# A change to a kernel

A Trainium2 kernel in raw Bass. Each change is traced through the code before it is run; then its result is given, and at the end why.

## The kernel

This version passes the check below.

~~~python
import concourse.bass as bass
from concourse import mybir
from contextlib import ExitStack
P = 128
SEQ = 256
HALF = 4
TILES = 2 * HALF
HW = HALF * P
GW = TILES * P
EPS = 1e-5
def sandwich(nc, x, A_param, B_vec, C_vec, D_vec, W_proj, b_proj, gamma, beta, W_r, W_k, W_v, mu_r, mu_k, out):
    fp32 = mybir.dt.float32
    ALU = mybir.AluOpType
    ACT = mybir.ActivationFunctionType
    AX = mybir.AxisListType.X
    tokens = x.shape[0] * x.shape[1]
    GROUPS = tokens // GW
    LAST = GROUPS - 1
    x_dram = x.rearrange("b l c -> (b l) c").rearrange("(n p) c -> p n c", p=P)
    out_dram = out.rearrange("b l c -> (b l) c").rearrange("(n p) c -> p n c", p=P)
    def column(v):
        return v.rearrange("(p a) -> p a", a=1)
    ctx = ExitStack()
    with ctx:
        def sb(name, *shape):
            return ctx.enter_context(nc.sbuf_tensor(name, [P, *shape], fp32))
        def pb(name):
            return ctx.enter_context(nc.psum_tensor(name, [P, HW], fp32))
        def sem(name):
            return ctx.enter_context(nc.semaphore(name))
        ident = sb("ident", P)
        prefix_ones = sb("prefix_ones", SEQ)
        neg_half = sb("neg_half", TILES)
        eps_tile = sb("eps_tile", TILES)
        a_col = sb("a_col", 1)
        b_col = sb("b_col", 1)
        c_col = sb("c_col", 1)
        d_col = sb("d_col", 1)
        bias_col = sb("bias_col", 1)
        bias_row = sb("bias_row", P)
        gamma_row = sb("gamma_row", P)
        beta_row = sb("beta_row", P)
        mu_rows = sb("mu_rows", 2, P)
        w_rk = sb("w_rk", 2, P)
        w_pv = sb("w_pv", 2, P)
        a_pow = sb("a_pow", 1, 8)
        pow_up = sb("pow_up", SEQ)
        pow_down = sb("pow_down", SEQ)
        pow_token = sb("pow_token", 2, P)
        mixed = sb("mixed", 4, P)
        mixed_T = sb("mixed_T", 4, P)
        pv_T = sb("pv_T", 2, P)
        sums = sb("sums", 8)
        x_all = sb("x_all", GROUPS * GW)
        xn = [sb(f"xn{h}", HW) for h in range(2)]
        xn_pow = [sb(f"xn_pow{h}", HW) for h in range(2)]
        xnT = [sb(f"xnT{h}", HW) for h in range(2)]
        conv_scaled = [sb(f"conv_scaled{h}", HW) for h in range(2)]
        conv = [sb(f"conv{h}", HW) for h in range(2)]
        gelu = [sb(f"gelu{h}", HW) for h in range(2)]
        y = [sb(f"y{h}", HW) for h in range(2)]
        ts_ = [sb(f"t_scaled{h}", HW) for h in range(2)]
        tsT = [sb(f"tsT{h}", 2, SEQ + 1) for h in range(2)]
        k_act = [sb(f"k_act{h}", HW) for h in range(2)]
        tanh = [sb(f"tanh{h}", HW) for h in range(2)]
        f = [sb(f"f{h}", HW) for h in range(2)]
        junk = sb("junk", GW)
        def stats(name):
            return {"raw": sb(f"{name}_raw", TILES, 6),
                    **{k: sb(f"{name}_{k}", TILES) for k in ("diff", "m2", "sq", "msum", "negmean", "ve", "r")}}
        Sx, Sy, St, Sf = (stats(n) for n in ("sx", "sy", "st", "sf"))
        z_var = sb("z_var", TILES)
        z_ve = sb("z_ve", TILES)
        z_r = sb("z_r", TILES)
        x_bias = sb("x_bias", TILES)
        y_shift = sb("y_shift", TILES)
        t_shift = sb("t_shift", TILES)
        f_shift = sb("f_shift", TILES)
        out_bias = sb("out_bias", TILES)
        ps_xT, ps_prefix, ps_z0, ps_z1, ps_tT, ps_k, ps_r, ps_v = (
            pb(n) for n in ("ps_xT", "ps_prefix", "ps_z0", "ps_z1", "ps_tT", "ps_k", "ps_r", "ps_v"))
        ps_z = [ps_z0, ps_z1]
        s_vecs, s_rows, s_wts = sem("vecs_loaded"), sem("rows_loaded"), sem("weights_loaded")
        s_const, s_A, s_pow, s_chain = sem("constants"), sem("A_ready"), sem("powers_ready"), sem("setup_chain")
        s_mixed, s_setupT, s_ready = sem("mixed_ready"), sem("setup_transposed"), sem("weights_ready")
        s_bias, s_filled = sem("bias_ready"), sem("filled")
        s_x0, s_x1, s_xrest = sem("x0_loaded"), sem("x1_loaded"), sem("x_rest_loaded")
        x_stats, x_moments, x_scale = sem("x_stats"), sem("x_moments"), sem("x_scale")
        xn_ready, xn_pow_ready, xT_ready, xT_copied = (sem(n) for n in (
            "xn_ready", "xn_pow_ready", "xT_ready", "xT_copied"))
        prefix_ready, scaled_ready, conv_ready, gelu_ready = (sem(n) for n in (
            "prefix_ready", "scaled_ready", "conv_ready", "gelu_ready"))
        z_ready, y_scaled, y_ready = sem("z_ready"), sem("y_scaled"), sem("y_ready")
        z_squares, z_scale = sem("z_squares"), sem("z_scale")
        y_stats, y_moments, y_scale, t_ready = (sem(n) for n in ("y_stats", "y_moments", "y_scale", "t_ready"))
        t_stats, t_moments, t_scale = sem("t_stats"), sem("t_moments"), sem("t_scale")
        ts_ready, tT_ready, tT_copied = sem("ts_ready"), sem("tT_ready"), sem("tT_copied")
        k_ready, r_ready, relu_done, k_act_ready, tanh_done, v_ready, f_ready = (sem(n) for n in (
            "k_ready", "r_ready", "relu_done", "k_act_ready", "tanh_done", "v_ready", "f_ready"))
        f_stats, f_moments, f_scale = sem("f_stats"), sem("f_moments"), sem("f_scale")
        out_partial, out_ready, stored = sem("out_partial"), sem("out_ready"), sem("stored")
        pc = {n: sem(f"pool_{n}") for n in ("x", "z", "y", "t", "f", "f_shift")}
        dc = {n: (sem(f"dve_{n}_diff"), sem(f"dve_{n}_sq")) for n in ("x", "y", "t", "f")}
        block = ctx.enter_context(nc.Block())
        def tile(t, j):
            return t[:, j * P:(j + 1) * P]
        def xa(g, j, n=1):
            return x_all[:, bass.ds(g * GW + j * P, n * P)]
        def later(eng, s, value, g):
            if not isinstance(g, int) or value > 0:
                eng.wait_ge(s, value)
        @block.sync
        def _(sp):
            sp.dma_start(x_all[:, 0:GW].rearrange("p (n c) -> p n c", c=P), x_dram[:, 0:TILES, :]).then_inc(s_x0, 16)
            sp.dma_start(x_all[:, GW:2 * GW].rearrange("p (n c) -> p n c", c=P),
                         x_dram[:, TILES:2 * TILES, :]).then_inc(s_x1, 16)
            with sp.Fori(2, GROUPS) as g:
                sp.dma_start(x_all[:, bass.ds(g * GW, GW)].rearrange("p (n c) -> p n c", c=P),
                             x_dram[:, bass.ds(g * TILES, TILES), :]).then_inc(s_xrest, 16)
            with sp.Fori(0, GROUPS) as g:
                sp.wait_ge(out_ready, g + 1)
                sp.dma_start(out_dram[:, bass.ds(g * TILES, TILES), :],
                             x_all[:, bass.ds(g * GW, GW)].rearrange("p (n c) -> p n c", c=P)).then_inc(stored, 16)
            sp.wait_ge(stored, 16 * GROUPS)
        @block.gpsimd
        def _(pool):
            g_ = nc.gpsimd
            g_.memset(ident[:], 0.0).then_inc(s_filled, 1)
            g_.memset(prefix_ones[:], 1.0).then_inc(s_filled, 1)
            g_.memset(neg_half[:], -0.5)
            g_.memset(eps_tile[:], EPS)
            for h in range(2):
                g_.memset(tsT[h][:, :, 0:1], 0.0)
            pool.wait_ge(s_filled, 2)
            g_.affine_select(out=ident[:], in_=ident[:], compare_op=ALU.not_equal, fill=1.0, base=0,
                             pattern=[[-1, P]], channel_multiplier=1)
            g_.affine_select(out=prefix_ones[:], in_=prefix_ones[:], compare_op=ALU.is_ge, fill=0.0, base=0,
                             pattern=[[1, SEQ]], channel_multiplier=-1).then_inc(s_const, 1)
            def inverse_std(s, done, g):
                g_.tensor_tensor(s["r"][:], s["ve"][:], neg_half[:], ALU.pow).then_inc(done, 1)
                g_.tensor_scalar(s["negmean"][:], s["msum"][:], -0.5, None, ALU.mult).then_inc(done, 1)
                pool.wait_ge(done, 2 * g + 2)
            def pre_scale(g):
                pool.wait_ge(x_moments, g + 1)
                later(pool, xn_ready, 2 * g, g)
                inverse_std(Sx, pc["x"], g)
                g_.tensor_tensor(x_bias[:], Sx["negmean"][:], Sx["r"][:], ALU.mult).then_inc(x_scale, 1)
            def xn_times_pow(g, h):
                n = 2 * g + h
                pool.wait_ge(xn_ready, n + 1)
                later(pool, prefix_ready, n - 1, g)
                g_.tensor_tensor(xn_pow[h][:].rearrange("p (q l) -> p q l", l=SEQ),
                                 xn[h][:].rearrange("p (q l) -> p q l", l=SEQ),
                                 pow_token[:].rearrange("p j c -> p (j c)")[:, None, :].to_broadcast([P, 2, SEQ]),
                                 ALU.mult).then_inc(xn_pow_ready, 1)
            def z_scale_of(g):
                pool.wait_ge(z_squares, g + 1)
                later(pool, y_scaled, 2 * g, g)
                g_.tensor_tensor(z_ve[:], z_var[:], eps_tile[:], ALU.add).then_inc(pc["z"], 1)
                pool.wait_ge(pc["z"], g + 1)
                g_.tensor_tensor(z_r[:], z_ve[:], neg_half[:], ALU.pow).then_inc(z_scale, 1)
            def add_beta(g, h):
                pool.wait_ge(y_scaled, 2 * g + h + 1)
                yv = y[h][:].rearrange("p (j c) -> p j c", c=P)
                g_.tensor_tensor(yv, yv, beta_row[:, None, :].to_broadcast([P, HALF, P]), ALU.add).then_inc(y_ready, 1)
            def y_scale_of(g):
                pool.wait_ge(y_moments, g + 1)
                later(pool, t_ready, g, g)
                inverse_std(Sy, pc["y"], g)
                g_.tensor_tensor(y_shift[:], Sy["negmean"][:], Sy["r"][:], ALU.mult).then_inc(y_scale, 1)
            def t_scale_of(g):
                pool.wait_ge(t_moments, g + 1)
                later(pool, ts_ready, 2 * g, g)
                g_.tensor_tensor(St["r"][:], St["ve"][:], neg_half[:], ALU.pow).then_inc(t_scale, 1)
                g_.tensor_copy(t_shift[:], y_shift[:]).then_inc(pc["t"], 1)
            def f_scale_of(g):
                pool.wait_ge(f_moments, g + 1)
                inverse_std(Sf, pc["f"], g)
                g_.tensor_tensor(f_shift[:], Sf["negmean"][:], Sf["r"][:], ALU.mult).then_inc(pc["f_shift"], 1)
                later(pool, out_ready, g, g)
                pool.wait_ge(pc["t"], g + 1)
                pool.wait_ge(pc["f_shift"], g + 1)
                g_.tensor_tensor(out_bias[:], f_shift[:], t_shift[:], ALU.add).then_inc(f_scale, 1)
            def body(g, pre=True, mid=True, back=True):
                if back:
                    t_scale_of(g - 1)
                if mid:
                    z_scale_of(g)
                if pre:
                    pre_scale(g + 1)
                if mid:
                    add_beta(g, 0)
                    add_beta(g, 1)
                if pre:
                    xn_times_pow(g + 1, 0)
                if mid:
                    y_scale_of(g)
                if pre:
                    xn_times_pow(g + 1, 1)
                if back:
                    f_scale_of(g - 1)
            pool.wait_ge(s_const, 1)
            pre_scale(0)
            pool.wait_ge(s_pow, 1)
            xn_times_pow(0, 0)
            xn_times_pow(0, 1)
            pool.wait_ge(s_rows, 16 * 5)
            body(0, back=False)
            body(1)
            with pool.Fori(2, LAST) as g:
                body(g)
            body(LAST, pre=False)
            body(GROUPS, pre=False, mid=False)
        @block.scalar
        def _(act):
            a_ = nc.scalar
            for dst, src in ((a_col, A_param), (b_col, B_vec), (c_col, C_vec), (d_col, D_vec), (bias_col, b_proj)):
                act.dma_start(dst[:], column(src)).then_inc(s_vecs, 16)
            for i, w in enumerate((W_proj, W_v)):
                act.dma_start(w_pv[:, i, :], w).then_inc(s_wts, 16)
            for i, w in enumerate((W_r, W_k)):
                act.dma_start(w_rk[:, i, :], w).then_inc(s_wts, 16)
            for dst, src in ((mu_rows[:, 0, :], mu_r), (mu_rows[:, 1, :], mu_k), (bias_row[:], b_proj),
                             (gamma_row[:], gamma), (beta_row[:], beta)):
                act.dma_start(dst, src.partition_broadcast(P)).then_inc(s_rows, 16)
            act.wait_ge(s_vecs, 16 * 5)
            a_.activation(a_pow[:, 0, 0:1], a_col[:], ACT.Sigmoid).then_inc(s_A, 1)
            def normalise(g, h):
                n = 2 * g + h
                act.wait_ge(x_scale, g + 1)
                later(act, xT_ready, n - 1, g)
                later(act, xn_pow_ready, n - 1, g)
                for j in range(HALF):
                    k = h * HALF + j
                    last = a_.activation(tile(xn[h], j), xa(g, k), ACT.Identity, bias=x_bias[:, k:k + 1],
                                         scale=Sx["r"][:, k:k + 1])
                last.then_inc(xn_ready, 1)
            def copy_xT(g, h):
                n = 2 * g + h
                act.wait_ge(xT_ready, n + 1)
                later(act, z_ready, n - 1, g)
                a_.activation(xnT[h][:], ps_xT[:], ACT.Identity, bias=bias_col[:]).then_inc(xT_copied, 1)
            def gelu_of(g, h):
                n = 2 * g + h
                act.wait_ge(conv_ready, n + 1)
                later(act, z_ready, n - 1, g)
                a_.activation(gelu[h][:], conv[h][:], ACT.Gelu).then_inc(gelu_ready, 1)
            def square_z(g):
                later(act, z_scale, g, g)
                for h in range(2):
                    act.wait_ge(z_ready, 2 * g + h + 1)
                    for j in range(HALF):
                        k = h * HALF + j
                        last = a_.activation(tile(junk, k), tile(ps_z[h], j), ACT.Square, scale=float(P) ** -0.5,
                                             accum_out=z_var[:, k:k + 1])
                last.then_inc(z_squares, 1)
            def finish(g):
                act.wait_ge(out_partial, g + 1)
                for k in range(TILES):
                    last = a_.activation(xa(g, k), xa(g, k), ACT.Identity, bias=out_bias[:, k:k + 1])
                last.then_inc(out_ready, 1)
            def copy_tT(g, h):
                n = 2 * g + h
                act.wait_ge(tT_ready, n + 1)
                later(act, r_ready, n - 1, g)
                a_.activation(tsT[h][:, :, 1:SEQ + 1], ps_tT[:].rearrange("p (q l) -> p q l", l=SEQ),
                              ACT.Copy).then_inc(tT_copied, 1)
            def relu_k(g, h):
                n = 2 * g + h
                act.wait_ge(k_ready, n + 1)
                later(act, v_ready, n - 1, g)
                a_.activation(k_act[h][:], ps_k[:], ACT.Relu).then_inc(relu_done, 1)
            def square_k(g, h):
                act.wait_ge(relu_done, 2 * g + h + 1)
                a_.activation(k_act[h][:], k_act[h][:], ACT.Square).then_inc(k_act_ready, 1)
            def tanh_r(g, h):
                n = 2 * g + h
                act.wait_ge(r_ready, n + 1)
                later(act, f_ready, n - 1, g)
                a_.activation(tanh[h][:], ps_r[:], ACT.Tanh, scale=0.5).then_inc(tanh_done, 1)
            def body(g, pre=True, mid=True, back=True, post=True):
                if mid:
                    copy_xT(g, 0)
                    gelu_of(g, 0)
                    copy_xT(g, 1)
                    gelu_of(g, 1)
                if post:
                    finish(g - 2)
                if mid:
                    square_z(g)
                if back:
                    copy_tT(g - 1, 0)
                    copy_tT(g - 1, 1)
                if pre:
                    normalise(g + 1, 0)
                if back:
                    relu_k(g - 1, 0)
                    tanh_r(g - 1, 0)
                    square_k(g - 1, 0)
                if pre:
                    normalise(g + 1, 1)
                if back:
                    relu_k(g - 1, 1)
                    tanh_r(g - 1, 1)
                    square_k(g - 1, 1)
            normalise(0, 0)
            normalise(0, 1)
            act.wait_ge(s_bias, 1)
            body(0, back=False, post=False)
            body(1, post=False)
            with act.Fori(2, LAST) as g:
                body(g)
            body(LAST, pre=False)
            body(GROUPS, pre=False, mid=False)
            finish(LAST)
        @block.vector
        def _(dve):
            v_ = nc.vector
            link_count = [0]
            def link(ins):
                link_count[0] += 1
                ins.then_inc(s_chain, 1)
                dve.wait_ge(s_chain, link_count[0])
            def moments(s, name, g, source, stats_done, moments_done, used, ready=None):
                for k in range(TILES):
                    if ready is not None and k % HALF == 0:
                        dve.wait_ge(ready, 2 * g + k // HALF + 1)
                    last = v_.bn_stats(s["raw"][:, k, :], source(k))
                last.then_inc(stats_done, 1)
                join(s, name, g, stats_done, moments_done, used)
            def join(s, name, g, stats_done, moments_done, used, eps=EPS):
                even_mean, even_m2, odd_mean, odd_m2 = (s["raw"][:, :, c] for c in (1, 2, 4, 5))
                dve.wait_ge(stats_done, g + 1)
                later(dve, used, g, g)
                v_.tensor_tensor(s["diff"][:], even_mean, odd_mean, ALU.subtract).then_inc(dc[name][0], 1)
                v_.tensor_tensor(s["msum"][:], even_mean, odd_mean, ALU.add)
                v_.scalar_tensor_tensor(s["m2"][:], even_m2, P * eps, odd_m2, ALU.add, ALU.add)
                dve.wait_ge(dc[name][0], g + 1)
                v_.scalar_tensor_tensor(s["sq"][:], s["diff"][:], 0.25, s["diff"][:], ALU.mult,
                                        ALU.mult).then_inc(dc[name][1], 1)
                dve.wait_ge(dc[name][1], g + 1)
                v_.scalar_tensor_tensor(s["ve"][:], s["m2"][:], 1.0 / P, s["sq"][:], ALU.mult,
                                        ALU.add).then_inc(moments_done, 1)
            def pre_moments(g):
                if isinstance(g, int) and g < 2:
                    dve.wait_ge((s_x0, s_x1)[g], 16)
                else:
                    dve.wait_ge(s_xrest, 16 * (GROUPS - 2))
                moments(Sx, "x", g, lambda k: xa(g, k), x_stats, x_moments, x_scale)
            def convolve(g, h):
                n = 2 * g + h
                dve.wait_ge(prefix_ready, n + 1)
                v_.tensor_tensor(conv_scaled[h][:].rearrange("p (q l) -> p q l", l=SEQ),
                                 ps_prefix[:].rearrange("p (q l) -> p q l", l=SEQ),
                                 pow_down[:, None, :].to_broadcast([P, 2, SEQ]), ALU.mult).then_inc(scaled_ready, 1)
                dve.wait_ge(scaled_ready, n + 1)
                dve.wait_ge(xT_copied, n + 1)
                later(dve, gelu_ready, n - 1, g)
                v_.scalar_tensor_tensor(conv[h][:], ps_xT[:], d_col[:], conv_scaled[h][:], ALU.mult,
                                        ALU.add).then_inc(conv_ready, 1)
            def scale_z(g, h):
                dve.wait_ge(z_scale, g + 1)
                for j in range(HALF):
                    k = h * HALF + j
                    last = v_.scalar_tensor_tensor(tile(y[h], j), tile(ps_z[h], j), z_r[:, k:k + 1], gamma_row[:],
                                                   ALU.mult, ALU.mult)
                last.then_inc(y_scaled, 1)
            def residual(g):
                dve.wait_ge(y_scale, g + 1)
                for k in range(TILES):
                    last = v_.scalar_tensor_tensor(xa(g, k), tile(y[k // HALF], k % HALF), Sy["r"][:, k:k + 1],
                                                   xa(g, k), ALU.mult, ALU.add)
                last.then_inc(t_ready, 1)
            def scale_t(g, h):
                n = 2 * g + h
                dve.wait_ge(t_scale, g + 1)
                later(dve, tT_ready, n - 1, g)
                v_.tensor_tensor(ts_[h][:].rearrange("p (j c) -> p j c", c=P),
                                 xa(g, h * HALF, HALF).rearrange("p (j c) -> p j c", c=P),
                                 St["r"][:, h * HALF:(h + 1) * HALF, None].to_broadcast([P, HALF, P]),
                                 ALU.mult).then_inc(ts_ready, 1)
            def gate(g, h):
                n = 2 * g + h
                dve.wait_ge(v_ready, n + 1)
                dve.wait_ge(tanh_done, n + 1)
                v_.scalar_tensor_tensor(f[h][:], tanh[h][:], 1.0, ps_v[:], ALU.add, ALU.mult).then_inc(f_ready, 1)
            def gate_stats(g, h):
                dve.wait_ge(f_ready, 2 * g + h + 1)
                for j in range(HALF):
                    last = v_.bn_stats(Sf["raw"][:, h * HALF + j, :], tile(f[h], j))
                if h == 1:
                    last.then_inc(f_stats, 1)
                    join(Sf, "f", g, f_stats, f_moments, f_scale, 4 * EPS)
            def add_f(g):
                dve.wait_ge(f_scale, g + 1)
                for k in range(TILES):
                    last = v_.scalar_tensor_tensor(xa(g, k), tile(f[k // HALF], k % HALF), Sf["r"][:, k:k + 1],
                                                   xa(g, k), ALU.mult, ALU.add)
                last.then_inc(out_partial, 1)
            def body(g, pre=True, mid=True, back=True):
                if mid:
                    convolve(g, 0)
                    convolve(g, 1)
                if back:
                    dve.wait_ge(t_ready, g)
                    moments(St, "t", g - 1, lambda k: xa(g - 1, k), t_stats, t_moments, t_scale)
                if pre:
                    pre_moments(g + 1)
                if back:
                    scale_t(g - 1, 0)
                    scale_t(g - 1, 1)
                if mid:
                    scale_z(g, 0)
                    scale_z(g, 1)
                if back:
                    gate(g - 1, 0)
                    gate_stats(g - 1, 0)
                if mid:
                    moments(Sy, "y", g, lambda k: tile(y[k // HALF], k % HALF), y_stats, y_moments, y_scale, y_ready)
                if back:
                    gate(g - 1, 1)
                    gate_stats(g - 1, 1)
                    add_f(g - 1)
                if mid:
                    residual(g)
            pre_moments(0)
            dve.wait_ge(s_vecs, 16 * 5)
            v_.memset(pow_up[:, 0:1], 1.0)
            link(v_.tensor_tensor(pow_down[:, SEQ - 1:SEQ], c_col[:], b_col[:], ALU.mult))
            dve.wait_ge(s_A, 1)
            for k in range(8):
                n = 1 << k
                power = a_pow[:, 0, k:k + 1]
                v_.tensor_scalar(pow_up[:, n:2 * n], pow_up[:, 0:n], power, None, ALU.mult)
                step = v_.tensor_scalar(pow_down[:, SEQ - 2 * n:SEQ - n], pow_down[:, SEQ - n:SEQ], power, None,
                                        ALU.mult)
                if k < 7:
                    step = v_.tensor_tensor(a_pow[:, 0, k + 1:k + 2], power, power, ALU.mult)
                link(step)
            v_.tensor_copy(sums[:, 7:8], pow_up[:, 0:1]).then_inc(s_mixed, 1)
            dve.wait_ge(s_rows, 16 * 5)
            link(v_.reduce_sum(sums[:, 4:5], bias_row[:], axis=AX))
            link(v_.tensor_scalar(sums[:, 5:6], sums[:, 4:5], 1.0 / P, None, ALU.mult))
            v_.tensor_scalar(bias_col[:], bias_col[:], sums[:, 5:6], None, ALU.subtract).then_inc(s_bias, 1)
            dve.wait_ge(s_wts, 16 * 4)
            mixed_pairs = mixed[:].rearrange("p (w m) c -> p w m c", m=2)
            link(v_.tensor_tensor(mixed_pairs[:, :, 0, :], w_rk[:], mu_rows[:], ALU.mult))
            link(v_.tensor_tensor(mixed_pairs[:, :, 1, :], w_rk[:], mixed_pairs[:, :, 0, :], ALU.subtract))
            link(v_.reduce_sum(sums[:, 0:4], mixed[:], axis=AX))
            link(v_.tensor_scalar(sums[:, 0:4], sums[:, 0:4], 1.0 / P, None, ALU.mult))
            v_.tensor_tensor(mixed[:], mixed[:], sums[:, 0:4, None].to_broadcast([P, 4, P]),
                             ALU.subtract).then_inc(s_mixed, 1)
            dve.wait_ge(s_setupT, 1)
            v_.tensor_copy(pow_token[:].rearrange("p j c -> p (j c)"), ps_v[:, 0:SEQ]).then_inc(s_pow, 1)
            dve.wait_ge(s_setupT, 2)
            link(v_.reduce_sum(sums[:, 4:5], ps_k[:, 0:P], axis=AX))
            link(v_.tensor_scalar(sums[:, 5:6], sums[:, 4:5], 1.0 / P, None, ALU.mult))
            v_.tensor_scalar(pv_T[:, 0, :], ps_k[:, 0:P], sums[:, 5:6], None, ALU.subtract)
            v_.tensor_copy(pv_T[:, 1, :], ps_k[:, P:2 * P])
            dve.wait_ge(s_setupT, 3)
            v_.tensor_copy(mixed_T[:].rearrange("p w c -> p (w c)"), ps_r[:]).then_inc(s_ready, 1)
            body(0, back=False)
            body(1)
            with dve.Fori(2, LAST) as g:
                body(g)
            body(LAST, pre=False)
            body(GROUPS, pre=False, mid=False)
        @block.tensor
        def _(pe):
            t_ = nc.tensor
            pe.wait_ge(s_const, 1)
            pe.wait_ge(s_mixed, 1)
            for j in range(2):
                last = t_.transpose(ps_v[:, j * P:(j + 1) * P], pow_up[:, j * P:(j + 1) * P], ident[:])
            last.then_inc(s_setupT, 1)
            pe.wait_ge(s_wts, 16 * 4)
            for j in range(2):
                last = t_.transpose(ps_k[:, j * P:(j + 1) * P], w_pv[:, j, :], ident[:])
            last.then_inc(s_setupT, 1)
            pe.wait_ge(s_mixed, 2)
            for j in range(4):
                last = t_.transpose(ps_r[:, j * P:(j + 1) * P], mixed[:, j, :], ident[:])
            last.then_inc(s_setupT, 1)
            def transpose_xn(g, h):
                n = 2 * g + h
                pe.wait_ge(xn_ready, n + 1)
                later(pe, conv_ready, n, g)
                for j in range(HALF):
                    last = t_.transpose(tile(ps_xT, j), tile(xn[h], j), ident[:])
                last.then_inc(xT_ready, 1)
            def prefix_sum(g, h):
                n = 2 * g + h
                pe.wait_ge(xn_pow_ready, n + 1)
                later(pe, scaled_ready, n, g)
                for q in range(2):
                    t_.matmul(ps_prefix[:, q * SEQ:(q + 1) * SEQ], tile(xn_pow[h], 2 * q), prefix_ones[:],
                              start=True, stop=False)
                    last = t_.matmul(ps_prefix[:, q * SEQ + P:(q + 1) * SEQ], tile(xn_pow[h], 2 * q + 1),
                                     prefix_ones[:, 0:P], start=False, stop=True)
                last.then_inc(prefix_ready, 1)
            def project(g, h):
                n = 2 * g + h
                pe.wait_ge(gelu_ready, n + 1)
                pe.wait_ge(xT_copied, n + 1)
                later(pe, y_scaled, n - 1, g)
                for j in range(HALF):
                    t_.matmul(tile(ps_z[h], j), tile(gelu[h], j), pv_T[:, 0, :], start=True, stop=False)
                    last = t_.matmul(tile(ps_z[h], j), tile(xnT[h], j), ident[:], is_transpose=True,
                                     start=False, stop=True)
                last.then_inc(z_ready, 1)
            def transpose_t(g, h):
                n = 2 * g + h
                pe.wait_ge(ts_ready, n + 1)
                later(pe, tT_copied, n, g)
                for j in range(HALF):
                    last = t_.transpose(tile(ps_tT, j), tile(ts_[h], j), ident[:])
                last.then_inc(tT_ready, 1)
            def keys(g, h):
                n = 2 * g + h
                pe.wait_ge(tT_copied, n + 1)
                later(pe, relu_done, n, g)
                k_out = ps_k[:].rearrange("p (q l) -> p q l", l=SEQ)
                t_.matmul(k_out, mixed_T[:, 2, :], tsT[h][:, :, 1:SEQ + 1], start=True, stop=False)
                t_.matmul(k_out, mixed_T[:, 3, :], tsT[h][:, :, 0:SEQ], start=False, stop=True).then_inc(k_ready, 1)
            def gates(g, h):
                n = 2 * g + h
                later(pe, tanh_done, n, g)
                for j in range(HALF):
                    q, l = j // 2, (j % 2) * P
                    t_.matmul(tile(ps_r, j), tsT[h][:, q, l + 1:l + 1 + P], mixed_T[:, 0, :], start=True, stop=False)
                    last = t_.matmul(tile(ps_r, j), tsT[h][:, q, l:l + P], mixed_T[:, 1, :], start=False, stop=True)
                last.then_inc(r_ready, 1)
            def values(g, h):
                n = 2 * g + h
                pe.wait_ge(k_act_ready, n + 1)
                later(pe, f_ready, n, g)
                for j in range(HALF):
                    last = t_.matmul(tile(ps_v, j), tile(k_act[h], j), pv_T[:, 1, :], start=True, stop=True)
                last.then_inc(v_ready, 1)
            def body(g, mid=True, back=True):
                if mid:
                    transpose_xn(g, 0)
                    prefix_sum(g, 0)
                    transpose_xn(g, 1)
                    prefix_sum(g, 1)
                    project(g, 0)
                    project(g, 1)
                if back:
                    transpose_t(g - 1, 0)
                    keys(g - 1, 0)
                    transpose_t(g - 1, 1)
                    gates(g - 1, 0)
                    keys(g - 1, 1)
                    gates(g - 1, 1)
                    values(g - 1, 0)
                    values(g - 1, 1)
            pe.wait_ge(s_ready, 1)
            body(0, back=False)
            body(1)
            with pe.Fori(2, GROUPS) as g:
                body(g)
            body(GROUPS, mid=False)
_INS = ["x", "A_param", "B_vec", "C_vec", "D_vec", "W_proj", "b_proj", "gamma", "beta",
        "W_r", "W_k", "W_v", "mu_r", "mu_k"]
def kernel(**inputs):
    import numpy as _np
    import concourse.bacc as _bacc
    from concourse import mybir as _mybir
    from concourse.bass_utils import run_bass_kernel_spmd as _run
    nc = _bacc.Bacc("TRN2", target_bir_lowering=False, num_devices=1)
    arrays, args = {}, []
    for i, name in enumerate(_INS):
        a = _np.ascontiguousarray(inputs[("L0_attn_" if i < 9 else "L0_ffn_") + name])
        arrays[f"in_{name}"] = a
        args.append(nc.dram_tensor(f"in_{name}", a.shape, _mybir.dt.from_np(a.dtype), kind="ExternalInput").ap())
    shape = inputs["L0_attn_x"].shape
    args.append(nc.dram_tensor("out_x", shape, _mybir.dt.float32, kind="ExternalOutput").ap())
    sandwich(nc, *args)
    return _run(nc, [arrays], core_ids=[0]).results[0]["out_x"]
~~~

## The check

Each version is built for the chip and then run in the instruction-level simulator with its race detector on. The run must end, and the outputs must be finite and agree with the reference within bounds. A version can fail by a data race, a semaphore race, a deadlock, NaN or inf, wrong values, a read of memory that it has not written, or a refusal by the build. The simulator fills memory that was never written with NaN and refuses most reads of bytes that still belong to an earlier tile.

## Change 1, to the kernel above

~~~diff
--- before.py
+++ after.py
@@ -181,7 +181,9 @@
                 pool.wait_ge(pc["t"], g + 1)
                 pool.wait_ge(pc["f_shift"], g + 1)
                 g_.tensor_tensor(out_bias[:], f_shift[:], t_shift[:], ALU.add).then_inc(f_scale, 1)
-            def body(g, pre=True, mid=True, back=True):
+            def body(g, pre=True, mid=True, back=True, tail=True):
+                if tail:
+                    f_scale_of(g - 2)
                 if back:
                     t_scale_of(g - 1)
                 if mid:
@@ -197,20 +199,20 @@
                     y_scale_of(g)
                 if pre:
                     xn_times_pow(g + 1, 1)
-                if back:
-                    f_scale_of(g - 1)
             pool.wait_ge(s_const, 1)
             pre_scale(0)
             pool.wait_ge(s_pow, 1)
             xn_times_pow(0, 0)
             xn_times_pow(0, 1)
             pool.wait_ge(s_rows, 16 * 5)
-            body(0, back=False)
-            body(1)
-            with pool.Fori(2, LAST) as g:
+            body(0, back=False, tail=False)
+            body(1, tail=False)
+            body(2)
+            with pool.Fori(3, LAST) as g:
                 body(g)
             body(LAST, pre=False)
             body(GROUPS, pre=False, mid=False)
+            body(GROUPS + 1, pre=False, mid=False, back=False)
         @block.scalar
         def _(act):
             a_ = nc.scalar
@@ -278,15 +280,12 @@
                 act.wait_ge(r_ready, n + 1)
                 later(act, f_ready, n - 1, g)
                 a_.activation(tanh[h][:], ps_r[:], ACT.Tanh, scale=0.5).then_inc(tanh_done, 1)
-            def body(g, pre=True, mid=True, back=True, post=True):
+            def body(g, pre=True, mid=True, back=True, tail=True):
                 if mid:
                     copy_xT(g, 0)
                     gelu_of(g, 0)
                     copy_xT(g, 1)
                     gelu_of(g, 1)
-                if post:
-                    finish(g - 2)
-                if mid:
                     square_z(g)
                 if back:
                     copy_tT(g - 1, 0)
@@ -303,16 +302,19 @@
                     relu_k(g - 1, 1)
                     tanh_r(g - 1, 1)
                     square_k(g - 1, 1)
+                if tail:
+                    finish(g - 2)
             normalise(0, 0)
             normalise(0, 1)
             act.wait_ge(s_bias, 1)
-            body(0, back=False, post=False)
-            body(1, post=False)
-            with act.Fori(2, LAST) as g:
+            body(0, back=False, tail=False)
+            body(1, tail=False)
+            body(2)
+            with act.Fori(3, LAST) as g:
                 body(g)
             body(LAST, pre=False)
             body(GROUPS, pre=False, mid=False)
-            finish(LAST)
+            body(GROUPS + 1, pre=False, mid=False, back=False)
         @block.vector
         def _(dve):
             v_ = nc.vector
@@ -397,9 +399,13 @@
                     last = v_.scalar_tensor_tensor(xa(g, k), tile(f[k // HALF], k % HALF), Sf["r"][:, k:k + 1],
                                                    xa(g, k), ALU.mult, ALU.add)
                 last.then_inc(out_partial, 1)
-            def body(g, pre=True, mid=True, back=True):
+            def body(g, pre=True, mid=True, back=True, tail=True):
                 if mid:
                     convolve(g, 0)
+                if tail:
+                    gate(g - 2, 1)
+                    gate_stats(g - 2, 1)
+                if mid:
                     convolve(g, 1)
                 if back:
                     dve.wait_ge(t_ready, g)
@@ -409,18 +415,15 @@
                 if back:
                     scale_t(g - 1, 0)
                     scale_t(g - 1, 1)
+                if tail:
+                    add_f(g - 2)
                 if mid:
                     scale_z(g, 0)
                     scale_z(g, 1)
+                    moments(Sy, "y", g, lambda k: tile(y[k // HALF], k % HALF), y_stats, y_moments, y_scale, y_ready)
                 if back:
                     gate(g - 1, 0)
                     gate_stats(g - 1, 0)
-                if mid:
-                    moments(Sy, "y", g, lambda k: tile(y[k // HALF], k % HALF), y_stats, y_moments, y_scale, y_ready)
-                if back:
-                    gate(g - 1, 1)
-                    gate_stats(g - 1, 1)
-                    add_f(g - 1)
                 if mid:
                     residual(g)
             pre_moments(0)
@@ -459,12 +462,14 @@
             v_.tensor_copy(pv_T[:, 1, :], ps_k[:, P:2 * P])
             dve.wait_ge(s_setupT, 3)
             v_.tensor_copy(mixed_T[:].rearrange("p w c -> p (w c)"), ps_r[:]).then_inc(s_ready, 1)
-            body(0, back=False)
-            body(1)
-            with dve.Fori(2, LAST) as g:
+            body(0, back=False, tail=False)
+            body(1, tail=False)
+            body(2)
+            with dve.Fori(3, LAST) as g:
                 body(g)
             body(LAST, pre=False)
             body(GROUPS, pre=False, mid=False)
+            body(GROUPS + 1, pre=False, mid=False, back=False)
         @block.tensor
         def _(pe):
             t_ = nc.tensor
@@ -537,10 +542,8 @@
                 for j in range(HALF):
                     last = t_.matmul(tile(ps_v, j), tile(k_act[h], j), pv_T[:, 1, :], start=True, stop=True)
                 last.then_inc(v_ready, 1)
-            def body(g, mid=True, back=True):
-                if mid:
-                    transpose_xn(g, 0)
-                    prefix_sum(g, 0)
+            def body(g, pre=True, mid=True, back=True):
+                if mid:
                     transpose_xn(g, 1)
                     prefix_sum(g, 1)
                     project(g, 0)
@@ -551,15 +554,22 @@
                     transpose_t(g - 1, 1)
                     gates(g - 1, 0)
                     keys(g - 1, 1)
+                    values(g - 1, 0)
                     gates(g - 1, 1)
-                    values(g - 1, 0)
                     values(g - 1, 1)
+                if pre:
+                    transpose_xn(g + 1, 0)
+                    prefix_sum(g + 1, 0)
             pe.wait_ge(s_ready, 1)
+            transpose_xn(0, 0)
+            prefix_sum(0, 0)
             body(0, back=False)
             body(1)
-            with pe.Fori(2, GROUPS) as g:
+            body(2)
+            with pe.Fori(3, LAST) as g:
                 body(g)
-            body(GROUPS, mid=False)
+            body(LAST, pre=False)
+            body(GROUPS, pre=False, mid=False)
 _INS = ["x", "A_param", "B_vec", "C_vec", "D_vec", "W_proj", "b_proj", "gamma", "beta",
         "W_r", "W_k", "W_v", "mu_r", "mu_k"]
 def kernel(**inputs):
~~~

### Trace

1. Hunks in order.
- Pool `body`: `f_scale_of(g - 1)` at the end becomes `f_scale_of(g - 2)` at the start. It touches `Sf`, `f_shift`, `t_shift`, `out_bias`, `pc["t"]`, `f_scale`.
- Pool driver: peels `body(2)`, uses `Fori(3, LAST)`, adds `body(GROUPS + 1)`.
- Act `body`: `finish(g - 2)` moves to the end, and `post` becomes `tail`. The driver is peeled likewise, and the separate `finish(LAST)` becomes a body.
- DVE `body`: `gate`/`gate_stats` of half 1 slip to `g - 2`, between the two `convolve` calls. `add_f(g - 2)` goes before `scale_z`, and the y moments go before `gate(g - 1, 0)`. The driver is peeled.
- PE `body`: `values(g-1,0)` precedes `gates(g-1,1)`. `transpose_xn`/`prefix_sum` of half 0 go one group ahead to the end (`ps_xT`, `ps_prefix`), with a prologue for group 0.
No tile, shape or bank is added.

2. Trip coverage. DVE `gate(.,1)` and `add_f` run for g-2: body(2) gives 0, Fori g=3 gives 1, body(LAST) gives LAST-2, body(GROUPS) gives GROUPS-2, body(GROUPS+1) gives LAST. Act `finish` and Pool `f_scale_of` cover the same indices. PE half 0: the prologue gives 0, body(0) gives 1, body(2) gives 3, Fori g gives g+1 up to LAST, and body(LAST) has `pre=False`. Each group occurs once, provided GROUPS is at least 5. The shape of x is not printed, so that bound cannot be confirmed; at GROUPS=3, body(2) and body(LAST) would duplicate work. This stays a small residual risk.

3. Pool: is `t_shift` still the right group? Body(g) runs `f_scale_of(g - 2)` first, with `pool.wait_ge(pc["t"], g + 1)` becoming pc["t"] >= g-1. Body(2): >= 1, met by `t_scale_of(0)` in body(1). Then `t_scale_of(1)` overwrites `t_shift`. The reader and writer use the same partitions and columns, so each Q7 core handles its own share in order. `y_shift` is copied in `t_scale_of(g-1)` before `y_scale_of(g)` rewrites it. Closed.

4. `out_bias` and `Sf["r"]` overwrite. `later(pool, out_ready, g, g)` for index g-2 demands `finish(g-3)`, the last act of Act body(g-1). At g=3 this is out_ready >= 1, finish(0) in Act body(2), which needs add_f(0) in DVE body(2) and f_scale(0) in Pool body(2). Nothing there waits on Pool body(3). `Sf["r"]` of g-2 is written after f_moments >= g-1. That join follows add_f(g-3) in DVE order, and the queue is strict FIFO, so the reader is ahead. Closed.

5. Could split gate halves corrupt `f`, `tanh` or `Sf["raw"]`? DVE body(3): gate(1,1) writes f[1], whose last reader add_f(0) ran in body(2). Raw 4..7 are written and join(1) reads all eight; raw 0..3 came from gate_stats(1,0) in body(2). add_f(1) reads f[0] and f[1] before gate(2,0) overwrites f[0] later in body(3). Both values were awaited through `dve.wait_ge(f_ready, ...)` in `gate_stats`. Join(1) waits f_scale >= 1, so Pool has finished with `msum` and `ve` of group 0. For tanh[1], tanh_r(2,1) has n=5 and waits f_ready >= 4, which is gate(1,1). For tanh[0], tanh_r(2,0) waits f_ready >= 3, gate(1,0). Closed.

6. `ps_v`: values n waits f_ready >= n. values(2,0), n=4, needs gate(1,1), early in DVE body(3). values(2,1), n=5, needs gate(2,0), later in DVE body(3). Gate(2,0) needs v_ready 5 from values(2,0) and tanh_done 5. values(2,0) needs k_act_ready 5, and square_k(2,0) follows tanh_r(2,0), which needs r_ready 5 from gates(2,0), ahead of it on PE. No wait points backwards. Writer and reader never share the bank.

7. Does swapping `gates(g-1,1)` with `values(g-1,0)` lose an order? The tsT overwrite is guarded by `later(act, r_ready, n - 1, g)`: copy_tT(3,1), n=7, needs r_ready 6, gates(2,1), and keys(2,1) precedes that on PE. `ps_r` is guarded by tanh_done >= n. PE matmuls complete in program order, as the Trainium skill says under TensorE, so r_ready covers the earlier keys. Keys(2,1), placed before values(2,0), needs relu_done 5, which Act issues before its r_ready wait. Closed.

8. The early `transpose_xn(g + 1, 0)`. At g=3, n=8: it waits xn_ready >= 9 and conv_ready >= 8. Conv 8 is convolve(3,1), which itself waited xT_copied >= 8, so both readers of `ps_xT` are finished. xn_ready 9 is normalise(4,0) in Act body(3), waiting x_scale 5, xT_ready 7 and xn_pow_ready 7. All come from earlier work: pre_moments(4) in DVE body(3), pre_scale(4) in Pool body(3), transpose(3,0) in PE body(2). prefix_sum(4,0) waits xn_pow_ready 9 and scaled_ready 8. Pool xn_times_pow(4,0) follows add_beta(3), needing scale_z(3), and waits prefix_ready 7, reached in PE body(2). No cycle.

9. Is PE blocked before that point? values(2,1) needs square_k(2,1), which follows normalise(4,1): xT_ready 8 from transpose_xn(3,1) at the start of PE body(3), and xn_pow_ready 8 from Pool body(2). Then tanh_r(2,1) needs r_ready 6, ahead of values(2,1) on PE. Open to completion.

10. DVE front: convolve(3,0) waits prefix_ready 7, at the end of PE body(2). gate(1,1) waits v_ready 4 and tanh_done 4, both body(2) work. convolve(3,1) waits prefix_ready 8; Pool xn_times_pow(3,1) ends Pool body(2) after y_scale_of(2), which needs y_moments 3 from DVE body(2). add_f(1) waits f_scale 2; Pool f_scale_of(1) needs f_moments 2, just issued by DVE. The following t_scale_of(2) needs t_moments 3, before add_f. scale_z(3) needs z_scale 4, following those on Pool and needing square_z(3). project(3,1) has y_scaled >= 6 from body(2). Closed.

11. y moments before gate(g-1,0): y_ready 7 and 8 come from add_beta(3), whose Pool predecessors are z_scale_of(3) and pre_scale(4), both supplied before scale_z. residual(3) waits y_scale 4, after xn_times_pow(4,0). That needs xn_ready 9, ahead of Act's back-half waits. y is overwritten by scale_z only after residual(2) on DVE. Closed.

12. First trips. PE prologue: xn_ready >= 1 and xn_pow_ready >= 1, from normalise(0,0) and Pool's prologue. Zero-valued waits are skipped. Body(0): transpose_xn(0,1) waits conv_ready 1. convolve(0,0) needs xT_copied 1, given by Act after s_bias. Setup reads of ps_v, ps_k, ps_r finish before s_ready. DVE body(2): pre_moments(3) takes the s_xrest branch in full.

13. Drain. PE body(GROUPS): values(LAST,1) waits f_ready 2*GROUPS-1, gate(LAST,0) in DVE body(GROUPS). DVE body(GROUPS+1) then runs gate(LAST,1), join and add_f(LAST). Pool body(GROUPS+1) runs f_scale_of(LAST), with out_ready >= LAST from finish(LAST-1) in Act body(GROUPS). finish(LAST) fires out_ready GROUPS and the stores complete.

14. Semaphores: every moved increment stays on one engine in ascending index order, so no wait can be met by another increment. `finish(g-2)` waits out_partial >= g-1, the add_f of the same group.

15. Weighing: no fault found. The riskiest access is the early write of `ps_xT` by `transpose_xn(g + 1, 0)`, closed by `later(pe, conv_ready, n, g)` together with `dve.wait_ge(xT_copied, n + 1)`. Remaining doubt is a small GROUPS or an overlooked cycle. A pass is forecast.

Verdict before the run: it passes the check (chance of passing: 90 in 100).

### Result

The version failed with a data race.

~~~text
RaceCondition: Single-core race (core 0)
WRITE(t_shift) without proper synchronization with prior op READ(t_shift) which is Pool instruction #48, but this WRITE is only synchronized with Pool instructions through #47.
Prior Instruction I-185 :  PL TensorTensor wait:S[pool_f_shift]>=1 out=[dt.float32@out_bias_set:[[8, 128], [1, 8]]] in=[dt.float32@f_shift_set:[[8, 128], [1, 8]], dt.float32@t_shift_set:[[8, 128], [1, 8]]] op=AluOpType.add  update:S[f_scale]++1
Current Instruction I-189 :  PL TensorCopy out=[dt.float32@t_shift_set:[[8, 128], [1, 8]]] in=[dt.float32@y_shift_set:[[8, 128], [1, 8]]]  update:S[pool_t]++1
~~~

## Trying a fix

The message pairs Pool I-185, instruction #48, which reads `t_shift` into `out_bias` in `f_scale_of(0)`, with I-189, the `t_shift` copy of `t_scale_of(1)`; that write is ordered only through #47. Formerly DVE ran `add_f(0)`, which waits `f_scale`, before the t moments of group 1, so `t_moments` ordered the copy. The change puts `add_f(g - 2)` behind those moments. Program order alone does not satisfy the check, so `t_scale_of` must await `f_scale` for the preceding group. The same slip stands in `body(GROUPS)`: `add_f(LAST - 1)` reads `f[0]`, then `gate(LAST, 0)` rewrites it; `finish(LAST - 1)` now follows `tanh_r`, and without `mid` no `y_ready` wait intervenes. Waiting for `out_partial` in `gate` supplies that order.

~~~diff
--- before.py
+++ after.py
@@ -172,4 +172,5 @@
                 pool.wait_ge(t_moments, g + 1)
                 later(pool, ts_ready, 2 * g, g)
+                later(pool, f_scale, g, g)
                 g_.tensor_tensor(St["r"][:], St["ve"][:], neg_half[:], ALU.pow).then_inc(t_scale, 1)
                 g_.tensor_copy(t_shift[:], y_shift[:]).then_inc(pc["t"], 1)
@@ -384,4 +385,5 @@
             def gate(g, h):
                 n = 2 * g + h
+                later(dve, out_partial, g, g)
                 dve.wait_ge(v_ready, n + 1)
                 dve.wait_ge(tanh_done, n + 1)
~~~

For group g, `f_scale` at g means that `f_scale_of(g - 1)`, earlier on Pool, has read `t_shift`; `out_partial` at g means that `add_f(g - 1)`, earlier on DVE, has read `f`. Both waits are for earlier work of their own queue, so neither adds a cycle, and group 0 skips them. The remaining risk is another ordering that the moved calls lost, or the unprinted size of GROUPS. Chance of passing: 86 in 100.

The patched version passed the check.

The run confirms that the check passes with both waits; it does not test the `gate` hunk alone, and the patched version was not run on a chip. The patch cures the ordering fault that the check reports and keeps the moved stages. It orders a little more than it must: the `St["r"]` power op also waits for `f_scale`, though a wait directly before the `t_shift` copy would do. The `gate` wait adds an order only at `gate(LAST, 0)`; the other bodies already have it.

## Why change 1 failed

The rule comes from the message: between two compute instructions, a write must be synchronised with an earlier read even on the same engine. In the passing kernel the proof travelled through DVE, from `f_scale` to `t_moments`, and back to Pool.

Only the checker objects to the `t_shift` pair. Both operands use the same 128 partitions and layout, and the Trainium skill (GPSIMD Engine Reference) says each core starts instruction N+1 only after finishing its share of N.

The trace in hindsight. Step 3 closed the exact pair with "each Q7 core handles its own share in order". That answers the chip's hazard but not the checker's demand for a wait. It never asked which semaphore had protected the read before. Step 10 had the fact in hand, "needs t_moments 3, before add_f", but used it only against deadlock. Step 11 is wrong in a detail that makes no cycle: on Act the two `copy_tT` calls, with their waits, are part of the `back` work and stand before `normalise(g + 1, 0)`.

Step 5 is also too weak for the drain. The `f_ready` waits in `gate_stats` order a read after its write, not the next write after `add_f`'s read. In `body(GROUPS, pre=False, mid=False)` neither `v_ready` nor `tanh_done` depends on `add_f(LAST - 1)`. The checker would likely object there too, but no run tested that pair alone. The patched version closes it with `later(dve, out_partial, g, g)`. In bodies with `mid`, the y moments' waits on later DVE increments lie between the two.

To carry over. When a software-pipelined stage moves, list each overwrite of a buffer, those by the reading engine itself included, and find the wait that proves the last read finished, including proofs carried through another engine. Repeat this for the drain bodies, where skipped blocks take their waits with them.
